# A change to a kernel

A Trainium2 kernel in raw Bass. Each change is traced through the code before it is run; then its result is given, and at the end why.

## The inputs

From the reference program:

~~~python
kernel_name = 'mk_macaron_d1_jaxref_r8_90a7e0'
_drawn_inputs = setup_inputs
def setup_inputs(seed: int=0):
    np.random.seed(seed)
    _w = jnp.asarray
    def _L0_attn_setup():
        import jax, jax.numpy as jnp
        import numpy as np
        N_HEAD = 16
        EPS = 1e-05
        ROPE_BASE = 10000.0
        key = jax.random.key(seed)
        ks = jax.random.split(key, 6)
        B, T, C = (2, 256, 128)
        s = 0.02
        return {'x': jax.random.normal(ks[0], (B, T, C), dtype=jnp.float32), 'wq': jax.random.normal(ks[1], (C, C), dtype=jnp.float32) * s, 'wk': jax.random.normal(ks[2], (C, C), dtype=jnp.float32) * s, 'wv': jax.random.normal(ks[3], (C, C), dtype=jnp.float32) * s, 'wproj': jax.random.normal(ks[4], (C, C), dtype=jnp.float32) * s, 'g_rms': jnp.ones((C // N_HEAD,), dtype=jnp.float32)}
    _L0_attn_in = _L0_attn_setup()
    def _L0_ffn_setup():
        import jax, jax.numpy as jnp
        import numpy as np
        D_MODEL, D_FF, N_EXP = (128, 512, 8)
        key = jax.random.key(seed)
        ks = jax.random.split(key, 8)
        s = lambda fan_in: 1.0 / np.sqrt(fan_in)
        x = jax.random.normal(ks[0], (4, 256, D_MODEL), dtype=jnp.float32)
        Wr = jax.random.uniform(ks[1], (N_EXP, D_MODEL), jnp.float32, -s(D_MODEL), s(D_MODEL))
        br = jax.random.uniform(ks[2], (N_EXP,), jnp.float32, -s(D_MODEL), s(D_MODEL))
        W1 = jax.random.uniform(ks[3], (N_EXP, D_FF, D_MODEL), jnp.float32, -s(D_MODEL), s(D_MODEL))
        b1 = jax.random.uniform(ks[4], (N_EXP, D_FF), jnp.float32, -s(D_MODEL), s(D_MODEL))
        W2 = jax.random.uniform(ks[5], (N_EXP, D_MODEL, D_FF), jnp.float32, -s(D_FF), s(D_FF))
        b2 = jax.random.uniform(ks[6], (N_EXP, D_MODEL), jnp.float32, -s(D_FF), s(D_FF))
        return {'x': x, 'Wr': Wr, 'br': br, 'W1': W1, 'b1': b1, 'W2': W2, 'b2': b2}
    _L0_ffn_in = _L0_ffn_setup()
    _d = {'L0_attn_x': _L0_attn_in['x'], 'L0_attn_wq': _L0_attn_in['wq'], 'L0_attn_wk': _L0_attn_in['wk'], 'L0_attn_wv': _L0_attn_in['wv'], 'L0_attn_wproj': _L0_attn_in['wproj'], 'L0_attn_g_rms': _L0_attn_in['g_rms'], 'L0_ffn_Wr': _L0_ffn_in['Wr'], 'L0_ffn_br': _L0_ffn_in['br'], 'L0_ffn_W1': _L0_ffn_in['W1'], 'L0_ffn_b1': _L0_ffn_in['b1'], 'L0_ffn_W2': _L0_ffn_in['W2'], 'L0_ffn_b2': _L0_ffn_in['b2']}
    _x0 = _d['L0_attn_x']
    _d['L0_attn_x'] = jax.random.normal(jax.random.fold_in(jax.random.key(seed), 1), (16, 256, 128), dtype=_x0.dtype)
    del _x0
    return _d
def setup_inputs(seed=0):
    import zlib
    import numpy as np
    out = dict(_drawn_inputs(seed))
    spreads = {'L0_attn_g_rms': (1.0, 0.6)}
    factors = {'L0_attn_wq': 6.196, 'L0_attn_wk': 8.0, 'L0_attn_wv': 5.443, 'L0_attn_wproj': 5.307}
    for name, (base, spread) in spreads.items():
        noise = np.random.default_rng([zlib.crc32(name.encode()), seed]).standard_normal(out[name].shape)
        drawn = base * np.exp(spread * noise) if base else spread * noise
        out[name] = jnp.asarray(drawn.astype(out[name].dtype))
    for name, factor in factors.items():
        out[name] = (out[name] * factor).astype(out[name].dtype)
    return out
~~~

## The kernel

This version passes the check below. Parts that the changes do not touch are left out, as marked.

~~~python
import concourse.bass as bass
from concourse import mybir
from contextlib import ExitStack
import numpy as np
P = 128
SEQ_TILES = 2
N_SEQ = 16
N_TILES = N_SEQ * SEQ_TILES
T = SEQ_TILES * P
N_HEAD = 16
HD = P // N_HEAD
N_EXP = 8
D_FF = 512
FC = D_FF // P
EPS = 1e-5
S_TILES = N_TILES + N_EXP - 1
CH = 4
N_CHUNK = N_TILES // CH
GH = 4
N_GRP = N_HEAD // GH
R_XS = 7
R_WS = 3
R_YS = 3
LEAD = 5
SPLIT = 3 * HD
R_QK = 8
R_V = 5
MAX_LEAD = 6
QKT_LEAD = 7
FIRST = -20
N_LOT = 1 + N_CHUNK
HIGH_AT = {-12: 0, -5: 1}
GATHER_STEP = [-14, -14, -10, -10, -9, -5, -3, -1, -6, -3, -2, 1, 2, 5, 6, 9, 10, 13, 14, 17, 18, 21, 22, 25]
def program(nc, x, wqkvT, wpT, g_rms, wrT, br, w1T, b1, w2T, b2,
            ident, before, ones, expert_rank, tile_start, rope_cos, rope_sin, out):
    F32, F32R, I32, BF16 = mybir.dt.float32, mybir.dt.float32r, mybir.dt.int32, mybir.dt.bfloat16
    ALU, ACT, AX = mybir.AluOpType, mybir.ActivationFunctionType, mybir.AxisListType.X
    ds = bass.ds
    rows = nc.dram_tensor("rows", [N_TILES * P, 2 * P], F32).ap()
    mid = nc.dram_tensor("mid", [S_TILES * P, P], F32).ap()
    x_tiles = x.rearrange("(j p) d -> p j d", p=P)
    row_tiles = rows.rearrange("(j p) d -> p j d", p=P)
    ctx = ExitStack()
    with ctx:
        def sb(name, shape, dt=F32):
            return ctx.enter_context(nc.sbuf_tensor(name, shape, dt))
        def pb(name, shape=(P, 512), dt=F32):
            return ctx.enter_context(nc.psum_tensor(name, list(shape), dt))
        def sem(name):
            return ctx.enter_context(nc.semaphore(name))
        XX = sb("XX", [P, N_TILES, 2 * P])
        X, XN = XX[:, :, 0:P], XX[:, :, P:2 * P]
        W2 = sb("W2", [P, N_EXP * D_FF])
        B2 = sb("B2", [P, N_EXP * P])
        B1rows = sb("B1rows", [N_EXP * FC, P])
        B1T = sb("B1T", [P, N_EXP * FC])
        Wqkv = sb("Wqkv", [P, 3 * P])
        Wp = sb("Wp", [P, P])
        Wr = sb("Wr", [P, N_EXP])
        Br = sb("Br", [P, N_EXP])
        I = sb("I", [P, P])
        Before = sb("Before", [P, P])
        Ones = sb("Ones", [P, P])
        Rank = sb("Rank", [P, N_EXP])
        Start = sb("Start", [1, S_TILES])
        G8 = sb("G8", [P, HD])
        Cos = sb("Cos", [P, SEQ_TILES, HD])
        Sin = sb("Sin", [P, SEQ_TILES, HD])
        RopeA = sb("RopeA", [P, SEQ_TILES, 2, HD])
        RopeB = sb("RopeB", [P, SEQ_TILES, 2, HD])
        St = sb("St", [P, N_TILES, 6])
        Mean = sb("Mean", [P, N_TILES])
        Dm = sb("Dm", [P, N_TILES])
        Var = sb("Var", [P, N_TILES])
        LnVar = sb("LnVar", [P, N_TILES])
        NegMr = sb("NegMr", [P, N_TILES])
        Rstd = sb("Rstd", [P, N_TILES])
        XnT = sb("XnT", [P, 2, CH * P])
        Lg = sb("Lg", [P, N_TILES, N_EXP])
        Shift = sb("Shift", [P, N_TILES, N_EXP])
        WrSum = sb("WrSum", [P, N_EXP])
        Hot = sb("Hot", [P, N_TILES, N_EXP])
# ... lines 83 to 97 left out
        DivF = sb("DivF", [P, N_TILES])
        Col = sb("Col", [P, P], BF16)
        TileCol = sb("TileCol", [P, S_TILES], BF16)
        FromEnd = sb("FromEnd", [P, N_TILES], BF16)
# ... lines 102 to 125 left out
        HL = sb("HL", [P, 2, 2, SEQ_TILES, N_HEAD, 4, HD], F32R)
# ... lines 127 to 133 left out
        PS = pb("PS", [P, 8, 512])
        x_in = [sem(f"x_in{c}") for c in range(N_CHUNK)]
        turn_in = sem("turn_in")
        route_in = sem("route_in")
# ... lines 138 to 140 left out
        step_done = sem("step_done")
# ... lines 142 to 147 left out
        wr_sum = sem("wr_sum")
# ... lines 149 to 156 left out
        at_tile = sem("at_tile")
        ids_ready = sem("ids_ready")
        tok_ps = sem("tok_ps")
        tok_ready = sem("tok_ready")
        rows_out = [sem(f"rows_out{c}") for c in range(N_CHUNK)]
        b1_ps = sem("b1_ps")
        b1_ready = sem("b1_ready")
        b2_ready = sem("b2_ready")
        xs_in = [sem(f"xs_in{u}") for u in range(R_XS)]
        ws_ready = sem("ws_ready")
        xsT_ps = sem("xsT_ps")
        xsT_ready = sem("xsT_ready")
        bs_ready = sem("bs_ready")
        xb_ready = sem("xb_ready")
        h_ps = sem("h_ps")
        hA_ready = sem("hA_ready")
        hB_ready = sem("hB_ready")
        y_ps = sem("y_ps")
        y_ready = sem("y_ready")
        y_kept = [sem(f"y_kept{u}") for u in range(R_YS)]
        y_out = [sem(f"y_out{u}") for u in range(R_YS)]
        mid_in = [sem(f"mid_in{i}") for i in range(N_LOT + 1)]
        lot_stats = sem("lot_stats")
        lot_terms = sem("lot_terms")
        xn_seq = sem("xn_seq")
        filled6 = sem("filled6")
        emptied6 = sem("emptied6")
        filled7 = sem("filled7")
        emptied7 = sem("emptied7")
        ss_sum = sem("ss_sum")
        ss_ready = sem("ss_ready")
        ln_ready = sem("ln_ready")
        rr_ready = sem("rr_ready")
        rot_terms = sem("rot_terms")
        rot_ready = sem("rot_ready")
        rn_ready = sem("rn_ready")
        hi_ready = sem("hi_ready")
        hl_ready = sem("hl_ready")
        max_in = [sem(f"max_in{u}") for u in range(R_QK)]
        smax_ps = sem("smax_ps")
        smax_ready = sem("smax_ready")
        score_ps = sem("score_ps")
        exp_ready = sem("exp_ready")
        rden_ready = sem("rden_ready")
        const_done = sem("const_done")
        block = ctx.enter_context(nc.Block())
        N_ALL = N_SEQ * N_GRP
        END = N_ALL + 9
        LOT = [None, slice(0, 2), slice(2, CH)] + [slice(CH * c, CH * c + CH) for c in range(1, N_CHUNK)]
        LN = [slice(0, N_TILES)] + LOT[1:] + [slice(0, N_TILES)]
        STATS_AT = {(-15, -7, 1)[c - 1] if c < 4 else 8 * c - 26: c + 2 for c in range(1, N_CHUNK)}
        ROOT_AT = {(-14, -5, 2)[c - 1] if c < 4 else 8 * c - 23: c + 2 for c in range(1, N_CHUNK)}
        POOL_LOTS = 6
        EARLY = 8
        GATHER_AT = {}
        for j in range(EARLY, N_TILES):
            GATHER_AT.setdefault(GATHER_STEP[j - EARLY], []).append(j)
        FILL = {-18: 40, -16: 1, -14: 4, -13: 0, -12: 3, -10: 4, -9: 3, -8: 3, -7: 4, -6: 3, -5: 2, -4: 2, -3: 1, -2: 2, -1: 1}
        ROUTE_AT = list(range(N_ALL - 6, N_ALL + 1)) + [N_ALL + 5]
        def lot(j):
            return 1 if j < 2 else 2 + j // CH if j >= CH else 2
        HIGH, LOW = ((0, slice(0, 3, 2)), (1, slice(0, 2))), ((0, 1), (1, 2))
        def group(m):
            return 0 <= m < N_ALL
        def seq(n, lead):
            b, r = divmod(n + lead, N_GRP)
            return b if r == 0 and 0 <= b < N_SEQ else -1
        def score_bank(m, pair):
            return 4 if pair else 0 if m % 2 and group(m + MAX_LEAD) else 2
        def max_bank(m, pair):
            return 2 * ((m + pair) % 2)
        use6, use7 = {}, {}
        for n in range(FIRST, END):
            for what, lead in (("yb", -5), ("nmaxT", 2), ("proj", -8)):
                if seq(n, lead) >= 0:
                    use7[what, seq(n, lead)] = len(use7) + 1
            if seq(n, -7) >= 0 or seq(n, 17) >= 0:
                use7["turn", n] = len(use7) + 1
            if group(n - 1) and n % 2 == 0:
                use6["yu", n // 2 - 1] = len(use6) + 1
            for what, lead in (("qkv0", 16), ("qkv1", 14)):
                if seq(n, lead) >= 0:
                    use6[what, seq(n, lead)] = len(use6) + 1
            if group(n + QKT_LEAD):
                use7["qkT", n + QKT_LEAD] = len(use7) + 1
        def count(first, n, u):
            return len([t for t in range(first, n + 1) if t % R_YS == u])
        @block.sync
        def _(sp):
            for dst, src in ((I, ident), (Wr, wrT)):
                sp.dma_start(dst[:], src).then_inc(turn_in, 16)
            for c in range(N_CHUNK):
                a, b = c * CH, (c + 1) * CH
                sp.dma_start(X[:, a:b, :], x_tiles[:, a:b, :]).then_inc(x_in[c], 16)
            for dst, src in ((Ones, ones), (Br, br.partition_broadcast(P)), (Before, before),
                             (Rank, expert_rank), (Start, tile_start)):
                sp.dma_start(dst[:], src).then_inc(route_in, 16)
            sp.dma_start(B1rows[:], b1.rearrange("(r p) -> r p", p=P)).then_inc(b1_in, 16)
            for dst, src in ((W1, w1T), (W2, w2T), (B2, b2.partition_broadcast(P)), (Wqkv, wqkvT),
                             (G8, g_rms.partition_broadcast(P)), (Cos, rope_cos), (Sin, rope_sin)):
                sp.dma_start(dst[:], src).then_inc(w_in, 16)
            for g in range(N_GRP):
# ... lines 259 to 261 left out
            def experts(k):
                K0 = k * S_TILES
                for c in range(N_CHUNK):
                    a, b = c * CH, (c + 1) * CH
                    sp.wait_ge(xn_ready, N_CHUNK * k + c + 1)
                    sp.dma_start(row_tiles[:, a:b, :], XX[:, a:b, :]).then_inc(rows_out[c], 16)
                if k == 0:
                    for s in range(S_TILES):
                        sp.wait_ge(y_ready, s + 1)
                        sp.dma_start(mid[s * P:(s + 1) * P, :], Ys[:, s % R_YS, :]).then_inc(y_kept[s % R_YS], 16)
# ... lines 272 to 278 left out
            for u in range(R_YS):
                sp.wait_ge(y_out[u], 16 * count(S_TILES, 2 * S_TILES - 1, u))
        @block.gpsimd
        def _(pool):
            nc.gpsimd.iota(Col[:], [[1, P]], channel_multiplier=0, allow_small_or_imprecise_dtypes=True).then_inc(const_done, 1)
            nc.gpsimd.iota(TileCol[:], [[1, S_TILES]], channel_multiplier=0, allow_small_or_imprecise_dtypes=True).then_inc(const_done, 1)
            nc.gpsimd.iota(FromEnd[:], [[-1, N_TILES]], base=N_TILES, channel_multiplier=0, allow_small_or_imprecise_dtypes=True).then_inc(const_done, 1)
            nc.gpsimd.iota(Row[:], [[0, 1]], channel_multiplier=1, allow_small_or_imprecise_dtypes=True).then_inc(const_done, 1)
            nc.gpsimd.memset(Xs[:], 0.0).then_inc(const_done, 1)
            nc.gpsimd.memset(Smax[:], 0.0).then_inc(const_done, 1)
            nc.gpsimd.memset(HL[:, :, :, :, :, 3, :].rearrange("p u q t h d -> p (u q t h) d").bitcast(F32), 0.0).then_inc(const_done, 1)
            nc.gpsimd.memset(Vg[:], 0.0).then_inc(const_done, 1)
            pool.wait_ge(const_done, 8)
            nc.gpsimd.memset(Vg[:].rearrange("p u t k c -> p (u t k) c")[:, :, 0:GH * 32]
                             .rearrange("p n (h r) -> p n h r", r=32)[:, :, :, HD:HD + 1], 1.0).then_inc(const_done, 1)
            nc.gpsimd.memset(Zero[:], 0.0).then_inc(const_done, 1)
            nc.gpsimd.memset(HL[:, :, 1, :, :, 3, 0:1].rearrange("p u t h d -> p u (t h) d").bitcast(F32), 1.0).then_inc(const_done, 1)
            pool.wait_ge(const_done, 11)
            def experts(k):
                K0 = k * S_TILES
                def gather(t):
                    n = K0 + t
                    u = n % R_XS
                    if n >= R_XS:
                        pool.wait_ge(xsT_ps, n - R_XS + 1)
                        pool.wait_ge(y_ready, n - R_XS + 1)
                    pool.indirect_dma_start(
                        Xs[:, u, :], None, rows,
                        bass.IndirectOffsetOnAxis(ap=TokI[:, t:t + 1], axis=0),
                        bounds_check=N_TILES * P - 1, oob_is_err=False).then_inc(xs_in[u], 16)
                def scatter(t):
                    n = K0 + t
                    u = n % R_YS
                    pool.wait_ge(y_ready, n + 1)
                    pool.indirect_dma_start(
                        out, bass.IndirectOffsetOnAxis(ap=TokI[:, t:t + 1], axis=0),
                        Ys[:, u, :], None,
                        bounds_check=N_TILES * P - 1, oob_is_err=False).then_inc(y_out[u], 16)
                pool.wait_ge(tok_ready, k + 1)
                for c in range(N_CHUNK):
                    pool.wait_ge(rows_out[c], 16 * (k + 1))
                for t in range(S_TILES + k * LEAD):
                    if t < S_TILES:
                        gather(t)
                    if k and t >= LEAD:
                        scatter(t - LEAD)
            def fetch(j):
                pool.indirect_dma_start(
                    X[:, j, :], None, mid,
                    bass.IndirectOffsetOnAxis(ap=SlotI[:, j:j + 1], axis=0),
                    bounds_check=S_TILES * P - 1, oob_is_err=False).then_inc(mid_in[lot(j)], 16)
# ... lines 330 to 346 left out
            for u in range(R_YS):
                pool.wait_ge(y_kept[u], 16 * count(0, S_TILES - 1, u))
            for j in range(EARLY):
                fetch(j)
            pool.wait_ge(tables_ready, 1)
            def rope(b, tt):
# ... lines 353 to 359 left out
                nc.gpsimd.tensor_tensor(Rot[:, u, :, tt, :].rearrange("p q (h d) -> p q h d", d=HD), heads,
                                        RopeA[:, tt].unsqueeze(2).to_broadcast([P, 2, N_HEAD, HD]), ALU.mult)
                half = HD // 2
                swapped = RotB[:, :, tt, :].rearrange("p q (h d) -> p q h d", d=HD)
                for a, c in ((0, half), (half, 0)):
                    last = nc.gpsimd.tensor_tensor(swapped[:, :, :, a:a + half], heads[:, :, :, c:c + half],
                                                   RopeB[:, tt, :, a:a + half].unsqueeze(2).to_broadcast([P, 2, N_HEAD, half]),
                                                   ALU.mult)
                last.then_inc(rot_terms, 1)
                pool.wait_ge(rot_terms, 2 * b + tt + 1)
                nc.gpsimd.tensor_tensor(Rot[:, u, :, tt, :], Rot[:, u, :, tt, :], RotB[:, :, tt, :], ALU.add).then_inc(rot_ready, 1)
            def split(b):
# ... lines 372 to 377 left out
                if b >= len(HIGH_AT):
                    for qk, slots in HIGH:
                        hl = HL[:, u, qk].rearrange("p t h s d -> p (t h) s d")
                        last = nc.gpsimd.tensor_tensor(hl[:, :, slots, :],
                                                       Rn[:, u, n * qk:n * qk + n].unsqueeze(2).to_broadcast([P, n, 2, HD]),
                                                       Zero[:].unsqueeze(1).unsqueeze(1).to_broadcast([P, n, 2, HD]), ALU.add)
                    last.then_inc(hi_ready, 1)
                pool.wait_ge(hi_ready, b + 1)
# ... lines 386 to 390 left out
            for n in range(FIRST, END):
                if STATS_AT.get(n - 1, 0) >= POOL_LOTS:
                    lot_layernorm(STATS_AT[n - 1])
                if seq(n, 16) >= 0:
                    rope(seq(n, 16), 0)
# ... lines 396 to 401 left out
            experts(1)
        @block.tensor
        def _(pe):
            def turn_chunk(c, bank):
                for u in range(CH):
                    last = nc.tensor.transpose(PS[:, bank, u * P:(u + 1) * P], X[:, CH * c + u, :], I[:])
                last.then_inc(xnT_ps, 1)
            def logits(k, c, bank):
                pe.wait_ge(xnT_ready, N_CHUNK * k + c + 1)
                for u in range(CH):
                    j = CH * c + u
                    last = nc.tensor.matmul(PS[:, bank, j * N_EXP:(j + 1) * N_EXP],
                                            XnT[:, c % 2, u * P:(u + 1) * P], Wr[:],
                                            start=True, stop=True)
                last.then_inc(logits_ps, 1)
            def totals(k):
                pe.wait_ge(totals_ready, k + 1)
                tot = Seen[:, N_TILES - 1, :]
                nc.tensor.matmul(PS[:, 3, 0:N_EXP], Before[:], tot, start=True, stop=True)
                nc.tensor.matmul(PS[:, 3, N_EXP:2 * N_EXP], Ones[:], tot, start=True, stop=True).then_inc(counts_ps, 1)
            def invert(k):
                pe.wait_ge(ids_ready, 2 * k + 2)
                for j in range(N_TILES):
                    if j % (N_TILES // 2) == 0:
                        pe.wait_ge(at_col, 2 * k + 2 * j // N_TILES + 1)
                    last = nc.tensor.matmul(PS[:, 3, 0:2 * S_TILES], AtCol[:, j, :],
                                            Ids[:, j, :, :].rearrange("p a t -> p (a t)"),
                                            start=(j == 0), stop=(j == N_TILES - 1))
                last.then_inc(tok_ps, 1)
            def experts(k):
                K0 = k * S_TILES
                def x_transpose(t):
                    n = K0 + t
                    pe.wait_ge(xs_in[n % R_XS], 16 * (n // R_XS + 1))
                    if n >= 2:
                        pe.wait_ge(xsT_ready, n - 1)
                    nc.tensor.transpose(PS[:, n % 2, 0:P], Xs[:, n % R_XS, P:2 * P], I[:]).then_inc(xsT_ps, 1)
                def up(t):
                    n = K0 + t
                    pe.wait_ge(xsT_ready, n + 1)
                    pe.wait_ge(ws_ready, n + 1)
                    if n >= 2:
                        pe.wait_ge(hA_ready, n - 1)
                        pe.wait_ge(hB_ready, n - 1)
                    for c in range(FC):
                        last = nc.tensor.matmul(PS[:, 2 + 2 * (n % 2) + c // 2, (c % 2) * P:(c % 2 + 1) * P],
                                                Ws[:, n % R_WS, c * P:(c + 1) * P], XsT[:, n % 2, :],
                                                start=True, stop=True)
                    last.then_inc(h_ps, 1)
                def down(t):
                    n = K0 + t
                    e = pe.value_load(ExpI[0:1, t:t + 1], min_val=0, max_val=N_EXP - 1)
                    pe.wait_ge(hA_ready, n + 1)
                    pe.wait_ge(hB_ready, n + 1)
                    if n >= 2:
                        pe.wait_ge(y_ready, n - 1)
                    for c in range(FC):
                        last = nc.tensor.matmul(PS[:, 6 + n % 2, 0:P], HsT[:, n % 2, c, :],
                                                W2[:, ds(e * D_FF + c * P, P)], start=(c == 0), stop=(c == FC - 1))
                    last.then_inc(y_ps, 1)
                pe.wait_ge(slots_ready, k + 1)
                x_transpose(0)
                for t in range(S_TILES + 1):
                    if t < S_TILES:
                        up(t)
                    if t + 1 < S_TILES:
                        x_transpose(t + 1)
                    if t >= 1:
                        down(t - 1)
            pe.wait_ge(turn_in, 16 * 2)
            for c in range(N_CHUNK + 1):
                if c < N_CHUNK:
                    pe.wait_ge(x_in[c], 16)
                    if c >= 2:
                        pe.wait_ge(xnT_ready, c - 1)
                    turn_chunk(c, c % 2)
                if c >= 1:
                    logits(0, c - 1, 2)
                if c == N_CHUNK // 2:
                    pe.wait_ge(route_in, 16 * 5)
                    nc.tensor.matmul(PS[:, 5, 0:N_EXP], Ones[:], Wr[:], start=True, stop=True).then_inc(wr_sum, 1)
            pe.wait_ge(b1_in, 16)
            nc.tensor.transpose(PS[:, 4, 0:N_EXP * FC], B1rows[:], I[0:N_EXP * FC, 0:N_EXP * FC]).then_inc(b1_ps, 1)
            totals(0)
            invert(0)
            pe.wait_ge(w_in, 16 * 7)
            experts(0)
            def project_qkv(b, tt):
                if tt == 0:
                    pe.wait_ge(emptied7, use7["turn", N_GRP * b - 17])
                if use6[f"qkv{tt}", b] > 1:
                    pe.wait_ge(emptied6, use6[f"qkv{tt}", b] - 1)
                nc.tensor.matmul(PS[:, 6, 0:3 * P], XnT[:, b % 2, tt * P:(tt + 1) * P], Wqkv[:],
                                 start=True, stop=True).then_inc(filled6, 1)
            def qk_transpose(m):
                b, g = divmod(m, N_GRP)
                u = b % 2
                heads = slice(GH * g, GH * (g + 1))
                if g == 0:
                    pe.wait_ge(hl_ready, b + 1)
                before7 = [k for k, v in use7.items() if v == use7["qkT", m] - 1]
                if before7 and before7[0][0] != "qkT":
                    pe.wait_ge(emptied7, use7["qkT", m] - 1)
                for qk in range(2):
                    for tt in range(SEQ_TILES):
                        v = HL[:, u, qk, tt, heads].bitcast(F32).rearrange("p h s d -> p (h s d)")
                        last = nc.tensor.transpose(PS[:, 7, qk * T + tt * P:qk * T + (tt + 1) * P], v, I[:])
                last.then_inc(filled7, 1)
            def max_scores(m, pair):
                if pair == 0:
                    pe.wait_ge(emptied7, use7["qkT", m])
                if pair == 0 and m:
                    pe.wait_ge(smax_ready, 2 * m)
                if pair == 1 and group(m - MAX_LEAD):
                    pe.wait_ge(exp_ready, 2 * (m - MAX_LEAD) + 1)
                elif pair == 1 and m:
                    pe.wait_ge(smax_ready, 2 * m - 1)
                for tt in range(SEQ_TILES):
                    for h in (2 * pair, 2 * pair + 1):
                        rows = slice(32 * h, 32 * h + SPLIT)
                        last = nc.tensor.matmul(PS[:, max_bank(m, pair) + h % 2, tt * T:(tt + 1) * T],
                                                QkT[rows, m % R_QK, 0, tt * P:(tt + 1) * P],
                                                QkT[rows, m % R_QK, 1, :], start=True, stop=True)
                last.then_inc(smax_ps, 1)
            def max_transpose(b):
                pe.wait_ge(smax_ready, 2 * N_GRP * (b + 1))
                if not group(N_GRP * b - 2 + MAX_LEAD):
                    pe.wait_ge(emptied7, use7["nmaxT", b] - 1)
                for tt in range(SEQ_TILES):
                    last = nc.tensor.transpose(PS[:, 7, tt * P:(tt + 1) * P], Smax[:, b % 2, tt, :], I[:])
                last.then_inc(filled7, 1)
            def scores(m):
                b, g = divmod(m, N_GRP)
                pe.wait_ge(max_in[m % R_QK], 16 * (m // R_QK + 1))
                pe.wait_ge(smax_ready, min(2 * (m + MAX_LEAD - 1) + 1, 2 * N_ALL))
                if m:
                    pe.wait_ge(exp_ready, 2 * m)
                for c in range(SEQ_TILES):
                    for h in range(GH):
                        rows = slice(32 * h, 32 * h + SPLIT + 1)
                        last = nc.tensor.matmul(PS[:, score_bank(m, h // 2) + h % 2, c * T:(c + 1) * T],
                                                QkT[rows, m % R_QK, 1, c * P:(c + 1) * P],
                                                QkT[rows, m % R_QK, 0, :], start=True, stop=True)
                last.then_inc(score_ps, 1)
            def values(m):
                b, g = divmod(m, N_GRP)
                if m == N_ALL - 1:
                        pe.wait_ge(exp_ready, 2 * m + 2)
                if m % 2 == 0 and use6["yu", m // 2] > 1:
                    pe.wait_ge(emptied6, use6["yu", m // 2] - 1)
                weights = Vg[:, b % R_V].rearrange("p t k c -> p t (k c)")
                for c in range(SEQ_TILES):
                    for h in range(GH):
                        at = (GH * 32 + HD + 1) * g + 32 * h - (HD + 1) * (g % 2)
                        last = nc.tensor.matmul(PS[32 * h:32 * h + 32, 6, 0:T], weights[:, c, at:at + 32], Pt[:, m % 2, h, c, :],
                                                start=(m % 2 == 0 and c == 0), stop=(m % 2 == 1 and c == SEQ_TILES - 1))
                if m % 2 == 1:
                    last.then_inc(filled6, 1)
            def y_transpose(b):
                pe.wait_ge(emptied6, use6["yu", 2 * b + 1])
                for tt in range(SEQ_TILES):
                    for p in range(2):
                        at = (2 * tt + p) * P
                        last = nc.tensor.transpose(PS[:, 7, at:at + P], YuT[:, (2 * b + p) % N_GRP, tt * P:(tt + 1) * P], I[:])
                last.then_inc(filled7, 1)
            def turn(n):
                b, c = seq(n, -7), seq(n, 17)
                if b >= 0:
                    pe.wait_ge(emptied7, use7["yb", b])
                    for tt in range(SEQ_TILES):
                        last = nc.tensor.transpose(PS[:, 7, tt * P:(tt + 1) * P], Yn[:, tt, :], I[:])
                if c >= 0:
                    pe.wait_ge(xn_seq, c + 1)
                    for tt in range(SEQ_TILES):
                        last = nc.tensor.transpose(PS[:, 7, T + tt * P:T + (tt + 1) * P], XN[:, SEQ_TILES * c + tt, :], I[:])
                last.then_inc(filled7, 1)
            def project(b):
                pe.wait_ge(emptied7, use7["turn", N_GRP * b + 7])
                for tt in range(SEQ_TILES):
                    last = nc.tensor.matmul(PS[:, 7, tt * P:(tt + 1) * P], YnT[:, tt * P:(tt + 1) * P], Wp[:],
                                            start=True, stop=True)
                last.then_inc(filled7, 1)
            def fill(n):
                for _ in range(FILL.get(n, 0)):
                    nc.tensor.matmul(PS[:, 5, :], AtCol[:, 0, :], AtCol[:, 0:4, :].rearrange("p j d -> p (j d)"),
                                     start=True, stop=True)
            pe.wait_ge(wp_in, 16 * N_HEAD)
            for n in range(FIRST, END):
# ... lines 590 to 592 left out
                if group(n + MAX_LEAD):
                    max_scores(n + MAX_LEAD, 0)
                elif n % N_GRP != 3 and ("yb", seq(n, -5)) in use7:
                    pe.wait_ge(emptied7, use7["yb", seq(n, -5)] - 1)
                if seq(n, -5) >= 0:
# ... lines 598 to 604 left out
                if group(n - 1):
                    values(n - 1)
                if group(n + QKT_LEAD) and not group(n - 1):
                    qk_transpose(n + QKT_LEAD)
                if group(n + MAX_LEAD):
                    max_scores(n + MAX_LEAD, 1)
                if group(n + QKT_LEAD) and group(n - 1):
                    qk_transpose(n + QKT_LEAD)
                if seq(n, 16) >= 0:
# ... lines 614 to 618 left out
                if n in ROUTE_AT:
                    c = ROUTE_AT.index(n)
                    if c == 0:
                        pe.wait_ge(smax_ready, 2 * N_ALL)
                    else:
                        pe.wait_ge(xnT_ready, N_CHUNK + c)
                    pe.wait_ge(emptied7, use7["proj", 2 * c + 1])
                    turn_chunk(c, 0)
# ... lines 627 to 630 left out
        def _(act):
            def copy(dst, src):
                return nc.scalar.activation(dst, src, ACT.Copy)
            def inverse_deviation(i):
                r = LN[i]
                act.wait_ge(ln_var, i + 1)
                nc.scalar.activation(LnVar[:, r], Var[:, r], ACT.Ln).then_inc(ln_log, 1)
                act.wait_ge(ln_log, i + 1)
                nc.scalar.activation(Rstd[:, r], LnVar[:, r], ACT.Exp, scale=-0.5).then_inc(ln_rstd, 1)
            def chunk_copy(k, c, bank):
                act.wait_ge(xnT_ps, k * N_CHUNK + c + 1)
                if c >= 2:
                    act.wait_ge(logits_ps, k * N_CHUNK + c - 1)
                copy(XnT[:, c % 2, :], PS[:, bank, :]).then_inc(xnT_ready, 1)
            def normalise_rows(k, c):
                if c == 0:
                    act.wait_ge(ln_shift, k + 1)
                for j in range(CH * c, CH * (c + 1)):
                    last = nc.scalar.activation(XN[:, j, :], X[:, j, :], ACT.Identity,
                                                bias=NegMr[:, j:j + 1], scale=Rstd[:, j:j + 1])
                last.then_inc(xn_ready, 1)
            def ids(k):
                act.wait_ge(at_tile, k + 1)
                act.wait_ge(const_done, 11)
                if k:
                    act.wait_ge(tok_ps, k)
                nc.scalar.activation(Ids[:, :, 1, :], AtTile[:], ACT.Copy, scale=Row[:, 0:1]).then_inc(ids_ready, 1)
            def experts(k):
                K0 = k * S_TILES
                def x_evacuate(t):
                    n = K0 + t
                    act.wait_ge(xsT_ps, n + 1)
                    if n >= 2:
                        act.wait_ge(h_ps, n - 1)
                    copy(XsT[:, n % 2, :], PS[:, n % 2, 0:P]).then_inc(xsT_ready, 1)
                def relu(t):
                    n = K0 + t
                    act.wait_ge(h_ps, n + 1)
                    act.wait_ge(bs_ready, n + 1)
                    if n >= 2:
                        act.wait_ge(y_ps, n - 1)
                    for c in range(2):
                        last = nc.scalar.activation(HsT[:, n % 2, c, :], PS[:, 2 + 2 * (n % 2), c * P:(c + 1) * P],
                                                    ACT.Relu, bias=Bs[:, n % 2, c:c + 1])
                    last.then_inc(hA_ready, 1)
                def w_copy(t):
                    n = K0 + t
                    e = act.value_load(ExpI[0:1, t:t + 1], min_val=0, max_val=N_EXP - 1)
                    if n >= R_WS:
                        act.wait_ge(h_ps, n - R_WS + 1)
                    copy(Ws[:, n % R_WS, :], W1[:, ds(e * D_FF, D_FF)]).then_inc(ws_ready, 1)
                act.wait_ge(slots_ready, k + 1)
                act.wait_ge(w_in, 16 * 7)
                for t in range(R_WS):
                    w_copy(t)
                x_evacuate(0)
                for t in range(S_TILES):
                    relu(t)
                    if t + 1 < S_TILES:
                        x_evacuate(t + 1)
                    if t + R_WS < S_TILES:
                        w_copy(t + R_WS)
            nc.scalar.preload_act_table_set("natural_log_exp_and_others")
            for c in range(N_CHUNK):
                if c == N_CHUNK // 2:
                    inverse_deviation(0)
                chunk_copy(0, c, c % 2)
                if c > N_CHUNK // 2:
                    normalise_rows(0, c - N_CHUNK // 2 - 1)
            act.wait_ge(b1_ps, 1)
            copy(B1T[:], PS[:, 4, 0:N_EXP * FC]).then_inc(b1_ready, 1)
            for c in range(N_CHUNK // 2 - 1, N_CHUNK):
                normalise_rows(0, c)
            ids(0)
# ... lines 705 to 707 left out
            def exps(m, pair):
                if pair == 0:
                    act.wait_ge(score_ps, m + 1)
                nc.scalar.activation(Pt[:, m % 2, 2 * pair:2 * pair + 2, :, :].rearrange("p h c t -> p (h c t)"),
                                     PS[:, score_bank(m, pair):score_bank(m, pair) + 2, :].rearrange("p h t -> p (h t)"),
                                     ACT.Exp, bias=1.0).then_inc(exp_ready, 1)
            def yu_copy(j):
                b = j // 2
                act.wait_ge(filled6, use6["yu", j])
                if b >= 2:
                    act.wait_ge(filled7, use7["yb", b - 2])
                copy(YuT[:, j % N_GRP, :], PS[:, 6, 0:T]).then_inc(emptied6, 1)
            def max_copy(b):
                act.wait_ge(filled7, use7["nmaxT", b])
                if b >= 2:
                    act.wait_ge(score_ps, N_GRP * (b - 1))
                nc.scalar.activation(NmaxT[:, b % 2, :], PS[:, 7, 0:T], ACT.Copy, bias=-1.0, scale=-1.0).then_inc(emptied7, 1)
            def turn_copy(n):
                b, c = seq(n, -7), seq(n, 17)
                act.wait_ge(filled7, use7["turn", n])
                if b >= 0:
                    last = copy(YnT[:], PS[:, 7, 0:T])
                if c >= 0:
                    if c >= 2:
                        act.wait_ge(filled6, use6["qkv1", c - 2])
                    last = copy(XnT[:, c % 2, 0:T], PS[:, 7, T:2 * T])
                last.then_inc(emptied7, 1)
# ... lines 735 to 747 left out
            def qkT_copy(m):
                act.wait_ge(filled7, use7["qkT", m])
                if m >= R_QK:
                    act.wait_ge(score_ps, m - R_QK + 1)
                copy(QkT[:, m % R_QK].rearrange("p q t -> p (q t)"), PS[:, 7, :]).then_inc(emptied7, 1)
            def inverse_root(b):
                u = b % 2
                act.wait_ge(ss_ready, b + 1)
                if b >= 2:
                    act.wait_ge(rn_ready, b - 1)
                nc.scalar.activation(Rr[:, u], Ss[:, u], ACT.Ln).then_inc(ln_ready, 1)
                act.wait_ge(ln_ready, b + 1)
                nc.scalar.activation(Rr[:, u], Rr[:, u], ACT.Exp, scale=-0.5).then_inc(rr_ready, 1)
            def high(b):
                u, n = b % 2, SEQ_TILES * N_HEAD
                act.wait_ge(rn_ready, b + 1)
                for qk, slots in HIGH:
                    hl = HL[:, u, qk].rearrange("p t h s d -> p (t h) s d")
                    last = copy(hl[:, :, slots, :], Rn[:, u, n * qk:n * qk + n].unsqueeze(2).to_broadcast([P, n, 2, HD]))
                last.then_inc(hi_ready, 1)
            for n in range(FIRST, END):
# ... lines 769 to 774 left out
                if group(n):
                    exps(n, 1)
                if group(n - 1) and n % 2 == 0:
                    yu_copy(n // 2 - 1)
                if group(n + QKT_LEAD):
                    qkT_copy(n + QKT_LEAD)
                if n in ROOT_AT:
                    inverse_deviation(ROOT_AT[n])
                if seq(n, 12) >= 0:
                    inverse_root(seq(n, 12))
# ... lines 785 to 792 left out
            inverse_deviation(N_LOT + 1)
            for c in range(N_CHUNK):
                normalise_rows(1, c)
            ids(1)
            experts(1)
        @block.vector
        def _(dve):
            def link(ins):
                links[0] += 1
                ins.then_inc(step_done, 1)
                dve.wait_ge(step_done, links[0])
            links = [0]
            tt_, ts_ = nc.vector.tensor_tensor, nc.vector.tensor_scalar
            def stats(r, done):
                for j in range(r.start, r.stop):
                    last = nc.vector.bn_stats(St[:, j, :], X[:, j, :])
                last.then_inc(done, 1)
            def layernorm(i):
                r = LN[i]
                if 1 <= i <= N_LOT:
                    dve.wait_ge(lot_stats, i)
                else:
                    dve.wait_ge(stats_done, N_CHUNK + (N_SEQ if i else 0))
                tt_(Mean[:, r], St[:, r, 1], St[:, r, 4], ALU.add)
                tt_(Dm[:, r], St[:, r, 1], St[:, r, 4], ALU.subtract)
                link(tt_(Var[:, r], St[:, r, 2], St[:, r, 5], ALU.add))
                ts_(Mean[:, r], Mean[:, r], 0.5, None, ALU.mult)
                link(tt_(Dm[:, r], Dm[:, r], Dm[:, r], ALU.mult))
                link(nc.vector.scalar_tensor_tensor(out=Var[:, r], in0=Dm[:, r], scalar=P / 4.0, in1=Var[:, r],
                                                    op0=ALU.mult, op1=ALU.add))
                ts_(Var[:, r], Var[:, r], 1.0 / P, EPS, ALU.mult, ALU.add).then_inc(ln_var, 1)
            def logit_shift(k):
# ... lines 825 to 829 left out
                if k == 0:
                    dve.wait_ge(route_in, 16 * 5)
                    dve.wait_ge(wr_sum, 1)
                    link(nc.vector.tensor_copy(WrSum[:], PS[:, 5, 0:N_EXP]))
                link(tt_(Shift[:], NegMr[:].unsqueeze(2).to_broadcast(shape), WrSum[:].unsqueeze(1).to_broadcast(shape), ALU.mult))
                link(tt_(Shift[:], Shift[:], Br[:].unsqueeze(1).to_broadcast(shape), ALU.add))
            def route(k):
                shape = [P, N_TILES, N_EXP]
                over_tiles = lambda a: a.unsqueeze(1).to_broadcast(shape)
                over_experts = lambda a: a.unsqueeze(2).to_broadcast(shape)
                dve.wait_ge(logits_ps, N_CHUNK * (k + 1))
                logits = PS[:, 2 - k, 0:N_TILES * N_EXP].rearrange("p (j e) -> p j e", e=N_EXP)
                link(tt_(Lg[:], logits, over_experts(Rstd[:]), ALU.mult))
# ... lines 843 to 866 left out
                nc.vector.tensor_copy(ModF[:], Mod[:])
                dve.wait_ge(const_done, 11)
                link(nc.vector.tensor_copy(DivF[:], Div[:]))
                if k:
                    dve.wait_ge(ids_ready, 2 * k)
                wide = [P, N_TILES, S_TILES]
                tt_(AtTile[:], TileCol[:].unsqueeze(1).to_broadcast(wide),
                    DivF[:].unsqueeze(2).to_broadcast(wide), ALU.is_equal).then_inc(at_tile, 1)
                dve.wait_ge(at_tile, k + 1)
                tt_(Ids[:, :, 0, :], AtTile[:], FromEnd[:].unsqueeze(2).to_broadcast(wide), ALU.mult).then_inc(ids_ready, 1)
                for a in range(0, N_TILES, N_TILES // 2):
                    b = a + N_TILES // 2
                    wide = [P, N_TILES // 2, P]
                    tt_(AtCol[:, a:b, :], Col[:].unsqueeze(1).to_broadcast(wide),
                        ModF[:, a:b].unsqueeze(2).to_broadcast(wide), ALU.is_equal).then_inc(at_col, 1)
                shape_t = [1, S_TILES, N_EXP]
                link(tt_(ExpC[:], End[0:1, :].unsqueeze(1).to_broadcast(shape_t),
                         Start[:].unsqueeze(2).to_broadcast(shape_t), ALU.is_le))
                link(nc.vector.tensor_reduce(ExpF[:], ExpC[:], AX, ALU.add))
                ts_(ExpI[:], ExpF[:], float(N_EXP - 1), None, ALU.min).then_inc(slots_ready, 1)
# ... lines 887 to 896 left out
            def experts(k):
                K0 = k * S_TILES
                def load(t):
                    n = K0 + t
                    e = dve.value_load(ExpI[0:1, t:t + 1], min_val=0, max_val=N_EXP - 1)
                    if n >= 2:
                        dve.wait_ge(hA_ready, n - 1)
                        dve.wait_ge(hB_ready, n - 1)
                    nc.vector.tensor_copy(Bs[:, n % 2, :], B1T[:, ds(e * FC, FC)]).then_inc(bs_ready, 1)
                    dve.wait_ge(xs_in[n % R_XS], 16 * (n // R_XS + 1))
                    xs = Xs[:, n % R_XS, 0:P]
                    tt_(xs, xs, B2[:, ds(e * P, P)], ALU.add).then_inc(xb_ready, 1)
                def relu(t):
                    n = K0 + t
                    dve.wait_ge(h_ps, n + 1)
                    dve.wait_ge(bs_ready, n + 1)
                    if n >= 2:
                        dve.wait_ge(y_ps, n - 1)
                    for c in range(2, FC):
                        last = ts_(HsT[:, n % 2, c, :], PS[:, 3 + 2 * (n % 2), (c - 2) * P:(c - 1) * P],
                                   Bs[:, n % 2, c:c + 1], 0.0, ALU.add, ALU.max)
                    last.then_inc(hB_ready, 1)
                def output(t):
                    n = K0 + t
                    dve.wait_ge(y_ps, n + 1)
                    dve.wait_ge(xb_ready, n + 1)
                    if n >= R_YS:
                        if n - R_YS < S_TILES:
                            dve.wait_ge(y_kept[n % R_YS], 16 * count(0, n - R_YS, n % R_YS))
                        else:
                            dve.wait_ge(y_out[n % R_YS], 16 * count(S_TILES, n - R_YS, n % R_YS))
                    nc.vector.scalar_tensor_tensor(out=Ys[:, n % R_YS, :], in0=PS[:, 6 + n % 2, 0:P], scalar=0.5,
                                                   in1=Xs[:, n % R_XS, 0:P],
                                                   op0=ALU.mult, op1=ALU.add).then_inc(y_ready, 1)
                load(0)
                for t in range(S_TILES + 1):
                    if t < S_TILES:
                        relu(t)
                    if t + 1 < S_TILES:
                        load(t + 1)
                    if t >= 1:
                        output(t - 1)
            def reload(i):
                dve.wait_ge(mid_in[i], 16 * (LOT[i].stop - LOT[i].start))
                stats(LOT[i], lot_stats)
            link(nc.vector.memset(OneCol[:], 1.0))
            for c in range(N_CHUNK):
                dve.wait_ge(x_in[c], 16)
                stats(slice(CH * c, CH * c + CH), stats_done)
# ... lines 946 to 950 left out
            for qk in range(2):
                scale = HD ** -0.5 if qk == 0 else 1.0
                for a, c in ((0, half), (half, 0)):
                    wide = [P, SEQ_TILES, half]
                    g_same = G8[:, a:a + half].unsqueeze(1).to_broadcast(wide)
                    g_swap = G8[:, c:c + half].unsqueeze(1).to_broadcast(wide)
                    nc.vector.scalar_tensor_tensor(out=RopeA[:, :, qk, a:a + half], in0=Cos[:, :, a:a + half],
                                                   scalar=scale, in1=g_same, op0=ALU.mult, op1=ALU.mult)
# ... lines 959 to 963 left out
            layernorm(1)
            def xn(b):
                dve.wait_ge(ln_rstd, lot(SEQ_TILES * b) + 1)
                for j in range(SEQ_TILES * b, SEQ_TILES * (b + 1)):
                    last = ts_(XN[:, j, :], X[:, j, :], Mean[:, j:j + 1], Rstd[:, j:j + 1],
                               ALU.subtract, ALU.mult)
                last.then_inc(xn_seq, 1)
            def sums(b):
                u = b % 2
                dve.wait_ge(emptied6, use6["qkv1", b])
                if b >= 2:
                    dve.wait_ge(rr_ready, b - 1)
                nc.vector.tensor_reduce(Ss[:, u], Sq[:, u].rearrange("p q t (h d) -> p (q t h) d", d=HD),
                                        AX, ALU.add).then_inc(ss_sum, 1)
                dve.wait_ge(ss_sum, b + 1)
                ts_(Ss[:, u], Ss[:, u], 1.0 / HD, EPS, ALU.mult, ALU.add).then_inc(ss_ready, 1)
            def normalise(b):
                u = b % 2
                dve.wait_ge(rr_ready, b + 1)
                dve.wait_ge(rot_ready, SEQ_TILES * (b + 1))
                if b >= 2:
                    dve.wait_ge(hl_ready, b - 1)
                n = SEQ_TILES * 2 * N_HEAD
                tt_(Rn[:, u], Rot[:, u].rearrange("p q t (h d) -> p (q t h) d", d=HD),
                    Rr[:, u].unsqueeze(2).to_broadcast([P, n, HD]), ALU.mult).then_inc(rn_ready, 1)
            def low(b):
                u, n = b % 2, SEQ_TILES * N_HEAD
                dve.wait_ge(hi_ready, b + 1)
                for qk, lo in LOW:
                    hl = HL[:, u, qk].rearrange("p t h s d -> p (t h) s d")
                    last = tt_(hl[:, :, lo, :], Rn[:, u, n * qk:n * qk + n], hl[:, :, 0, :].bitcast(F32), ALU.subtract)
                last.then_inc(hl_ready, 1)
            def maxima(m, pair):
                b, g = divmod(m, N_GRP)
                dve.wait_ge(smax_ps, 2 * m + pair + 1)
                if b >= 2:
                    dve.wait_ge(filled7, use7["nmaxT", b - 2])
                at = 64 * pair + g
                nc.vector.tensor_reduce(Smax[:, b % 2, :, at:at + 33:32].rearrange("p t h -> p h t"),
                                        PS[:, max_bank(m, pair):max_bank(m, pair) + 2, :].rearrange("p h (t s) -> p h t s", s=T),
                                        AX, ALU.max).then_inc(smax_ready, 1)
            def y_normalise(b):
                dve.wait_ge(filled7, use7["yb", b])
                yb = PS[:, 7, :].rearrange("p (n r) -> p n r", r=32)[:, :, 0:2 * (HD + 1)].rearrange("p n (j r) -> p n j r", j=2)
                nc.vector.reciprocal(Rden[:], yb[:, :, :, HD]).then_inc(rden_ready, 1)
                dve.wait_ge(rden_ready, b + 1)
                if b >= 1:
                    dve.wait_ge(filled7, use7["turn", N_GRP * (b - 1) + 7])
                tt_(Yn[:].rearrange("p t (n j d) -> p (t n) j d", j=2, d=HD), yb[:, :, :, 0:HD],
                    Rden[:].unsqueeze(3).to_broadcast([P, SEQ_TILES * N_HEAD // 2, 2, HD]), ALU.mult)\
                    .then_inc(emptied7, 1)
            def residual(b):
                dve.wait_ge(filled7, use7["proj", b])
                xs = X[:, SEQ_TILES * b:SEQ_TILES * (b + 1), :]
                tt_(xs, PS[:, 7, 0:T].rearrange("p (t d) -> p t d", d=P), xs, ALU.add).then_inc(emptied7, 1)
                dve.wait_ge(emptied7, use7["proj", b])
                stats(slice(SEQ_TILES * b, SEQ_TILES * b + SEQ_TILES), stats_done)
            for n in range(FIRST, END):
                if group(n + MAX_LEAD):
                    maxima(n + MAX_LEAD, 0)
                if seq(n, -5) >= 0:
                    y_normalise(seq(n, -5))
                if seq(n, -8) >= 0:
                    residual(seq(n, -8))
                if group(n + MAX_LEAD):
                    maxima(n + MAX_LEAD, 1)
                if seq(n, 20) >= 0:
                    xn(seq(n, 20))
                if n == FIRST:
                    reload(2)
                    layernorm(2)
                if n in STATS_AT:
                    reload(STATS_AT[n])
                    if STATS_AT[n] < POOL_LOTS:
                        layernorm(STATS_AT[n])
                if seq(n, 13) >= 0:
                    sums(seq(n, 13))
                if seq(n, 11) >= 0 and n != -7:
                    normalise(seq(n, 11))
                if n == -11:
                    low(0)
                if n == -6:
                    normalise(1)
            layernorm(N_LOT + 1)
            logit_shift(1)
            route(1)
            experts(1)
def kernel(**inputs):
    import concourse.bacc as bacc
    from concourse.bass_utils import run_bass_kernel_spmd
    def lay(a):
        return np.ascontiguousarray(a)
    a = {n.replace("L0_attn_", "").replace("L0_ffn_", ""): np.asarray(v) for n, v in inputs.items()}
    inv_freq = (1.0 / np.float32(10000.0) ** (np.arange(0, HD, 2, dtype=np.float32) / np.float32(HD))).astype(np.float32)
    freqs = np.outer(np.arange(T, dtype=np.float32), inv_freq).astype(np.float32)
    def bf16(v):
        import ml_dtypes
        return v.astype(ml_dtypes.bfloat16).astype(np.float32).reshape(SEQ_TILES, P, HD // 2).transpose(1, 0, 2)
    cos, sin = bf16(np.cos(freqs)), bf16(np.sin(freqs))
    row = np.arange(P)
    arrays = {
        "x": lay(a["x"].reshape(N_TILES * P, P)),
        "wqkvT": lay(np.concatenate([a["wq"].T, a["wk"].T, a["wv"].T], 1)),
        "wpT": lay(a["wproj"].T),
        "g_rms": lay(a["g_rms"]),
        "wrT": lay(a["Wr"].T),
        "br": lay(a["br"]),
        "w1T": lay(a["W1"].transpose(2, 0, 1).reshape(P, N_EXP * D_FF)),
        "b1": lay(a["b1"].reshape(N_EXP * D_FF)),
        "w2T": lay(a["W2"].reshape(N_EXP, P, FC, P).transpose(3, 0, 2, 1).reshape(P, N_EXP * D_FF)),
        "b2": lay(a["b2"].reshape(N_EXP * P)),
        "ident": np.eye(P, dtype=np.float32),
        "before": (row[:, None] < row[None, :]).astype(np.float32),
        "ones": np.ones((P, P), np.float32),
        "expert_rank": np.tile(N_EXP - np.arange(N_EXP, dtype=np.float32), (P, 1)),
        "tile_start": (P * np.arange(S_TILES, dtype=np.float32))[None, :],
        "rope_cos": lay(np.concatenate([cos, cos], -1)),
        "rope_sin": lay(np.concatenate([sin, -sin], -1)),
    }
    nc = bacc.Bacc("TRN2", target_bir_lowering=False, num_devices=1)
    args = [nc.dram_tensor(n, v.shape, mybir.dt.from_np(v.dtype), kind="ExternalInput").ap() for n, v in arrays.items()]
    out = nc.dram_tensor("out", (N_TILES * P, P), mybir.dt.float32, kind="ExternalOutput").ap()
# ... lines 1086 to 1089 left out
~~~

## The check

Each version is built for the chip and then run in the instruction-level simulator with its race detector on. The run must end, and the outputs must be finite and agree with the reference within bounds. A version can fail by a data race, a semaphore race, a deadlock, NaN or inf, wrong values, a read of memory that it has not written, or a refusal by the build. The simulator fills memory that was never written with NaN and refuses most reads of bytes that still belong to an earlier tile.

## Change 1, to the kernel above

~~~diff
--- before.py
+++ after.py
@@ -29,6 +29,7 @@
 QKT_LEAD = 7
 FIRST = -20
 N_LOT = 1 + N_CHUNK
+XN4_LATE = -2
 HIGH_AT = {-12: 0, -5: 1}
 GATHER_STEP = [-14, -14, -10, -10, -9, -5, -3, -1, -6, -3, -2, 1, 2, 5, 6, 9, 10, 13, 14, 17, 18, 21, 22, 25]
 def program(nc, x, wqkvT, wpT, g_rms, wrT, br, w1T, b1, w2T, b2,
@@ -204,8 +205,8 @@
         END = N_ALL + 9
         LOT = [None, slice(0, 2), slice(2, CH)] + [slice(CH * c, CH * c + CH) for c in range(1, N_CHUNK)]
         LN = [slice(0, N_TILES)] + LOT[1:] + [slice(0, N_TILES)]
-        STATS_AT = {(-15, -7, 1)[c - 1] if c < 4 else 8 * c - 26: c + 2 for c in range(1, N_CHUNK)}
-        ROOT_AT = {(-14, -5, 2)[c - 1] if c < 4 else 8 * c - 23: c + 2 for c in range(1, N_CHUNK)}
+        STATS_AT = {(-15, -4, 1)[c - 1] if c < 4 else 8 * c - 26: c + 2 for c in range(1, N_CHUNK)}
+        ROOT_AT = {(-14, -3, 2)[c - 1] if c < 4 else 8 * c - 23: c + 2 for c in range(1, N_CHUNK)}
         POOL_LOTS = 6
         EARLY = 8
         GATHER_AT = {}
@@ -468,7 +469,11 @@
                         x_transpose(t + 1)
                     if t >= 1:
                         down(t - 1)
+            def fill_const(count):
+                for _ in range(count):
+                    nc.tensor.matmul(PS[:, 5, :], Col[:], Col[:].unsqueeze(1).to_broadcast([P, 4, P]), start=True, stop=True)
             pe.wait_ge(turn_in, 16 * 2)
+            pe.wait_ge(const_done, 1)
             for c in range(N_CHUNK + 1):
                 if c < N_CHUNK:
                     pe.wait_ge(x_in[c], 16)
@@ -482,8 +487,11 @@
                     nc.tensor.matmul(PS[:, 5, 0:N_EXP], Ones[:], Wr[:], start=True, stop=True).then_inc(wr_sum, 1)
             pe.wait_ge(b1_in, 16)
             nc.tensor.transpose(PS[:, 4, 0:N_EXP * FC], B1rows[:], I[0:N_EXP * FC, 0:N_EXP * FC]).then_inc(b1_ps, 1)
+            fill_const(20)
             totals(0)
+            fill_const(9)
             invert(0)
+            fill_const(9)
             pe.wait_ge(w_in, 16 * 7)
             experts(0)
             def project_qkv(b, tt):
@@ -1027,8 +1035,10 @@
                     residual(seq(n, -8))
                 if group(n + MAX_LEAD):
                     maxima(n + MAX_LEAD, 1)
-                if seq(n, 20) >= 0:
+                if seq(n, 20) >= 0 and n != XN4_LATE - 2:
                     xn(seq(n, 20))
+                if n == XN4_LATE:
+                    xn(4)
                 if n == FIRST:
                     reload(2)
                     layernorm(2)
~~~

### Trace

1. The diff by hunk.
 - Hunk 1: new constant `XN4_LATE = -2`.
 - Hunk 2: `STATS_AT` moves lot 4 from n=-7 to -4; `ROOT_AT` moves lot 4 from -5 to -3. Semaphores `mid_in[4]`, `lot_stats`, `ln_var`, `ln_log`, `ln_rstd`.
 - Hunk 3: new `fill_const`, writing `PS[:, 5, :]` (512 fp32, all of bank 5) from `Col`; new `pe.wait_ge(const_done, 1)`.
 - Hunk 4: `fill_const(20)` between the b1 transpose and `totals(0)`, `fill_const(9)` before and after `invert(0)`.
 - Hunk 5: `xn(4)` is skipped at n=-4 and done at n=-2 on the Vector queue. It writes `XN` tiles 8 and 9 and increments `xn_seq`.

2. Lot 4, arrival. `LOT[4]` is slice(8, 12). `GATHER_STEP` gives j=8..11 the steps -14, -14, -10, -10, so the Pool schedule places those fetches at n=-10 or before. `reload(4)` needs `mid_in[4]` at 16*4 = 64. Asking at n=-4 instead of -7 is only later. The lots stay in order: 3 at -15, 4 at -4, 5 at 1, so `lot_stats` 4 still belongs to lot 4.

3. Does the later root block `xn(4)`? `lot(8)` = 4, so `xn(4)` needs `ln_rstd >= 5`. ScalarE produces that in `inverse_deviation(4)` at n=-3, after `ln_var` 5, which VectorE gives at n=-4. VectorE asks at n=-2. At the old place n=-4, `xn` stands before the reload in the loop body, so VectorE would have waited there for its own later `layernorm(4)`; the skip removes that cycle. At the new place nothing in the chain waits on VectorE beyond n=-4.

4. Order of `xn_seq`. `seq(n, 20)` = 3 at n=-8, 4 at -4, 5 at 0. With the change, `xn(4)` runs at -2, before `xn(5)` at 0. TensorE turns sequence 4 where `seq(n, 17)` = 4, at n=-1, with `pe.wait_ge(xn_seq, 5)`. At n=-2, VectorE runs `maxima(4, 0)` and `maxima(4, 1)` first; they need TensorE work of step -2, which precedes the turn at -1. No cycle is seen. `xn(5)` uses tiles 10 and 11, also lot 4, already rooted. At the last trip, n=40, `xn(15)` is unchanged.

5. The new wait on `const_done`. Eight Pool instructions increment it before the first Pool wait, and `Col` is the first. Can a later one supply the 1? The Trainium skill's "GPSIMD Engine Reference" says an instruction completes only when all eight cores are done; its TensorE page calls the Pool queue strict FIFO per core. A later instruction therefore cannot complete before the `Col` iota has. The value 1 means that `Col` is written, and `Col` is not rewritten in printed lines.

6. Operands of the fill. `Col` is [128, 128] BF16 in SBUF for both roles; the moving side is 4 x 128 = 512 columns with a zero step, within one bank of fp32 output. The output is a 2-D view and the moving view is 3-D with the same count. `fill(n)` flattens its operand; whether the builder insists on that is not shown. The values in the iota are at most 128, finite. This leaves a small doubt about the build.

7. Who else holds bank 5 around `fill_const(20)`? TensorE writes `PS[:, 5, 0:N_EXP]` at c=4 with `.then_inc(wr_sum, 1)`. VectorE reads it in `logit_shift(0)`: `dve.wait_ge(route_in, 16 * 5)`, `dve.wait_ge(wr_sum, 1)`, then `link(nc.vector.tensor_copy(WrSum[:], PS[:, 5, 0:N_EXP]))`. Question: does TensorE wait for that read before the fill?

8. TensorE's waits from c=4 to the fill: `x_in[4..7]`, `xnT_ready` up to 8, `route_in` 80, `b1_in` 16. Only `xnT_ready` can carry VectorE progress. On ScalarE, `inverse_deviation(0)` before `chunk_copy(0, 4, 0)` waits `ln_var` 1, which precedes the read. After `chunk_copy(0, 5, 1)`, `normalise_rows(0, 0)` waits `ln_shift` 1, so `xnT_ready` 7 and 8 imply `ln_shift` 1.

9. Does `ln_shift` 1 imply the `WrSum` copy? The copy is wrapped in `link`, which increments `step_done`, and the two printed instructions after it are also `link` calls only. The `ln_shift` increment is in lines left out; those in `logit_shift` precede the copy, and ScalarE needs `NegMr` from that wait, not the copy. On the printed lines, the copy comes after the increment and no TensorE wait follows it. `totals_ready` would imply the copy, since `route(0)` uses the shift, but `totals(0)` stands after `fill_const(20)`.

10. Result of step 9: twenty matmuls with `start=True` write columns 0 to 511 of bank 5 on all four quadrants, while VectorE's read of columns 0 to 7 is unordered against them. If the fill gets there first, `WrSum` receives sums of `Col` products instead of router column sums. If both meet, the skill's PSUM page calls it a bank collision. In the earlier kernel the next writer of bank 5 was `up(1)`, after `totals` and `invert`, whose waits cover the copy.

11. The remaining fills. `fill_const(9)` after `totals(0)` lies behind `totals_ready` 1, thus behind the copy. The third lies before `up(1)`, which writes bank 5 on the same queue; matmuls complete in program order by the skill's TensorE page. The VectorE read of bank 5 then waits `h_ps` 2. Bank 4 with `B1T` and bank 3 with the `invert` accumulation are not touched by the fills.

12. Weighing. The lot 4 move and the late `xn(4)` hold. The fault met first is the write of bank 5 by `fill_const(20)` against the `WrSum` copy: the missing order is there on every schedule, even where timing lets the copy go first, so the race detector should report it. Wrong router values are possible only on some timings and rank below it. A build refusal over the broadcast view is a small remainder, as is a hidden increment that orders the copy.

Verdict before the run: it fails with a data race (chance of passing: 13 in 100).

### Result

The version failed with a data race.

~~~text
PsumBankConflict: PSUM bank conflict (core 0): PE WRITE(PS) and the earlier DVE READ(PS) both use PSUM bank 5, partitions 0-31, and nothing orders them: the earlier instruction is DVE instruction #42 and engine PE is only synchronized with DVE instructions through #41.
Prior Instruction I-11386 : DVE TensorCopy wait:S[wr_sum]>=1 out=[dt.float32@WrSum_set:[[8, 128], [1, 8]]] in=[dt.float32@PS_set+2560:[[4096, 128], [1, 8]]]  update:S[step_done]++1
Current Instruction I-1458 :  PE Matmult out=[dt.float32@PS_set+2560:[[4096, 128], [1, 512]]] in=[dt.bfloat16@Col_set:[[128, 128], [0, 4], [1, 128]], dt.bfloat16@Col_set:[[128, 128], [1, 128]]] start_tensor_calc=True stop_tensor_calc=True tile_size=(128, 128) tile_position=(0, 0) 
~~~

## Trying a fix

Step 10 found it: the PE write is `fill_const(20)` on bank 5, the DVE read is the `WrSum` copy, instruction #42, and PE is ordered only through #41. Moving the fills to bank 7, idle until `down(1)`, needs no added wait.

~~~diff
--- before.py
+++ after.py
@@ -472,5 +472,5 @@
             def fill_const(count):
                 for _ in range(count):
-                    nc.tensor.matmul(PS[:, 5, :], Col[:], Col[:].unsqueeze(1).to_broadcast([P, 4, P]), start=True, stop=True)
+                    nc.tensor.matmul(PS[:, 7, :], Col[:], Col[:].unsqueeze(1).to_broadcast([P, 4, P]), start=True, stop=True)
             pe.wait_ge(turn_in, 16 * 2)
             pe.wait_ge(const_done, 1)
~~~

No printed line before `experts(0)` touches bank 7. Its next writer, `down(1)`, follows all the fills on the TensorE queue with `start=True`, and VectorE reads it only after `y_ps` 2. No count changes and no wait is added. The main risk is a later fault that the stop hid, such as the moved lot 4 or `xn(4)`; the printed order gives none. Chance of passing: 85 in 100.

The patched version passed the check.

The run confirms that with the fills on bank 7 the conflict is gone and the change otherwise passes; the patched version was not run on a chip. The patch cures the fault with no added order and gives up no overlap or part of the change. Another place to mend, not run here, is the order itself: have TensorE wait before the first fill for a semaphore that the `WrSum` copy raises on completion, as it already raises `step_done` through `link`, at the price of a wait.

## Why change 1 failed

The deciding rule, that two engines must not touch one PSUM bank and quadrant without an order between them, is in the message and in the Trainium skill's PSUM page. Before the change, `totals(0)` and `invert(0)` stood ahead of the next write to bank 5 and protected the copy. By that page, an overlap on a chip raises `PSUM_COLLISION` and can corrupt the read; by the code, a fill that lands first leaves wrong `WrSum` values.

The trace in hindsight. The verdict before the run was right. Steps 7 to 10 decided it: `wr_sum` protects the read's start, not its end, and the order that TensorE did have stopped one VectorE instruction short.

Step 9 rested on left-out lines for the `ln_shift` increment, and steps 9 to 11 for what `totals_ready` implies; the call of `logit_shift(0)` is left out as well. The failing run already settled step 6's build doubt: the `[0, 4]` broadcast operand was built and reached the simulator. The patched version keeps the lot 4 move, the late `xn(4)` and the `const_done` wait, and the check accepts them together; no run tested them one by one.

To carry over. When filler matmuls are added to a queue, list the last read or write by each other engine in the quadrants of the PSUM bank that the fillers write, and find the wait on TensorE that implies that this access has completed. The next access by another engine there must likewise wait for the fillers. A semaphore that starts the access, or one raised by that engine just before it, does not cover it.
